# Sharing the softmax row scaling between GpSimd and the Vector engine in the attention loop

A Trainium2 kernel in raw Bass, reviewed for correctness before it was run.

## The reference

~~~python
import numpy as np
import jax
import jax.numpy as jnp
def _softmax(x, axis=-1):
    return jax.nn.softmax(x, axis=axis)
def _gelu(x):
    return jax.nn.gelu(x, approximate=True)
def _silu(x):
    return jax.nn.silu(x)
def _sigmoid(x):
    return jax.nn.sigmoid(x)
def _layernorm(x, axis=-1, eps=1e-05):
    m = jnp.mean(x, axis=axis, keepdims=True)
    v = jnp.var(x, axis=axis, keepdims=True)
    return (x - m) / jnp.sqrt(v + eps)
def _scatter_add(tgt, idx, src, axis=0):
    return tgt.at[idx].add(src)
def _segment_sum(src, seg, n):
    return jax.ops.segment_sum(src, seg, n)
kernel_name = 'mk_prb_d1_jaxref_r8_cccf64'
def setup_inputs(seed: int=0):
    np.random.seed(seed)
    _w = jnp.asarray
    def _L0_attn_setup():
        import jax, jax.numpy as jnp
        import numpy as np
        HIDDEN = 256
        NUM_HEADS = 16
        Q_A_RANK = 192
        KV_A_RANK = 64
        Q_NOPE = 128
        Q_ROPE = 64
        Q_HEAD = Q_NOPE + Q_ROPE
        V_HEAD = 128
        K_PE = Q_ROPE
        ROPE_THETA = 10000.0
        ROPE_SCALE = 1.0
        EPS = 1e-06
        def rms_norm(x, w):
            var = jnp.mean(jnp.square(x), axis=-1, keepdims=True)
            return x * jax.lax.rsqrt(var + EPS) * w
        def rotate_half(x):
            x1, x2 = jnp.split(x, 2, axis=-1)
            return jnp.concatenate([-x2, x1], axis=-1)
        def apply_rotary(x, cos, sin):
            return x * cos + rotate_half(x) * sin
        key = jax.random.key(seed)
        ks = jax.random.split(key, 9)
        def init(k, shape):
            fan_in = shape[0]
            return (jax.random.normal(k, shape, dtype=jnp.float32) / np.sqrt(fan_in)).astype(jnp.float32)
        B, S = (2, 256)
        return {'h': jax.random.normal(ks[0], (B, S, HIDDEN), dtype=jnp.float32), 'w_q_a': init(ks[1], (HIDDEN, Q_A_RANK)), 'g_q_a': jnp.ones((Q_A_RANK,), dtype=jnp.float32), 'w_q_b': init(ks[2], (Q_A_RANK, NUM_HEADS * Q_HEAD)), 'w_kv_a': init(ks[3], (HIDDEN, KV_A_RANK + K_PE)), 'g_kv_a': jnp.ones((KV_A_RANK,), dtype=jnp.float32), 'w_kv_b': init(ks[4], (KV_A_RANK, NUM_HEADS * (Q_NOPE + V_HEAD))), 'w_o': init(ks[5], (NUM_HEADS * V_HEAD, HIDDEN))}
    _L0_attn_in = _L0_attn_setup()
    def _L0_ffn_setup():
        import jax, jax.numpy as jnp
        import numpy as np
        B, S, H = (2, 128, 256)
        E, K, F = (64, 8, 96)
        CAP = 64
        key = jax.random.key(seed)
        k1, k2, k3, k4, k5 = jax.random.split(key, 5)
        scale_h = 1.0 / np.sqrt(H)
        scale_f = 1.0 / np.sqrt(F)
        return {'hidden_states': jax.random.normal(k1, (B, S, H), jnp.float32), 'router_w': jax.random.normal(k2, (E, H), jnp.float32) * scale_h, 'w_gate': jax.random.normal(k3, (E, H, F), jnp.float32) * scale_h, 'w_up': jax.random.normal(k4, (E, H, F), jnp.float32) * scale_h, 'w_down': jax.random.normal(k5, (E, F, H), jnp.float32) * scale_f}
    _L0_ffn_in = _L0_ffn_setup()
    _d = {'L0_attn_h': _L0_attn_in['h'], 'L0_attn_w_q_a': _L0_attn_in['w_q_a'], 'L0_attn_g_q_a': _L0_attn_in['g_q_a'], 'L0_attn_w_q_b': _L0_attn_in['w_q_b'], 'L0_attn_w_kv_a': _L0_attn_in['w_kv_a'], 'L0_attn_g_kv_a': _L0_attn_in['g_kv_a'], 'L0_attn_w_kv_b': _L0_attn_in['w_kv_b'], 'L0_attn_w_o': _L0_attn_in['w_o'], 'L0_ffn_router_w': _L0_ffn_in['router_w'], 'L0_ffn_w_gate': _L0_ffn_in['w_gate'], 'L0_ffn_w_up': _L0_ffn_in['w_up'], 'L0_ffn_w_down': _L0_ffn_in['w_down']}
    _x0 = _d['L0_attn_h']
    _d['L0_attn_h'] = jax.random.normal(jax.random.fold_in(jax.random.key(seed), 1), (4, 512, 256), dtype=_x0.dtype)
    del _x0
    return _d
def reference(L0_attn_h, L0_attn_w_q_a, L0_attn_g_q_a, L0_attn_w_q_b, L0_attn_w_kv_a, L0_attn_g_kv_a, L0_attn_w_kv_b, L0_attn_w_o, L0_ffn_router_w, L0_ffn_w_gate, L0_ffn_w_up, L0_ffn_w_down):
    def _L0_attn_ref(h, w_q_a, g_q_a, w_q_b, w_kv_a, g_kv_a, w_kv_b, w_o):
        import jax, jax.numpy as jnp
        import numpy as np
        HIDDEN = 256
        NUM_HEADS = 16
        Q_A_RANK = 192
        KV_A_RANK = 64
        Q_NOPE = 128
        Q_ROPE = 64
        Q_HEAD = Q_NOPE + Q_ROPE
        V_HEAD = 128
        K_PE = Q_ROPE
        ROPE_THETA = 10000.0
        ROPE_SCALE = 1.0
        EPS = 1e-06
        def rms_norm(x, w):
            var = jnp.mean(jnp.square(x), axis=-1, keepdims=True)
            return x * jax.lax.rsqrt(var + EPS) * w
        def rotate_half(x):
            x1, x2 = jnp.split(x, 2, axis=-1)
            return jnp.concatenate([-x2, x1], axis=-1)
        def apply_rotary(x, cos, sin):
            return x * cos + rotate_half(x) * sin
        B, S, _ = h.shape
        H = NUM_HEADS
        q_a = rms_norm(h @ w_q_a, g_q_a)
        q = (q_a @ w_q_b).reshape(B, S, H, Q_HEAD).transpose(0, 2, 1, 3)
        q_nope, q_pe = (q[..., :Q_NOPE], q[..., Q_NOPE:])
        kv_a = h @ w_kv_a
        kv_nope, k_pe = (kv_a[..., :KV_A_RANK], kv_a[..., KV_A_RANK:])
        kv_nope = rms_norm(kv_nope, g_kv_a)
        kv = (kv_nope @ w_kv_b).reshape(B, S, H, Q_NOPE + V_HEAD).transpose(0, 2, 1, 3)
        k_nope, v = (kv[..., :Q_NOPE], kv[..., Q_NOPE:])
        t = jnp.arange(S, dtype=jnp.float32) / ROPE_SCALE
        inv_freq = 1.0 / ROPE_THETA ** (jnp.arange(0, Q_ROPE, 2, dtype=jnp.float32) / Q_ROPE)
        freqs = t[:, None] * inv_freq[None, :]
        emb = jnp.concatenate([freqs, freqs], axis=-1)
        cos = jnp.cos(emb)[None, None]
        sin = jnp.sin(emb)[None, None]
        q_pe = apply_rotary(q_pe, cos, sin)
        k_pe = apply_rotary(k_pe[:, None, :, :], cos, sin)
        k_pe = jnp.broadcast_to(k_pe, (B, H, S, K_PE))
        q_full = jnp.concatenate([q_nope, q_pe], axis=-1)
        k_full = jnp.concatenate([k_nope, k_pe], axis=-1)
        scale = 1.0 / np.sqrt(Q_HEAD)
        attn = jnp.einsum('bhqd,bhkd->bhqk', q_full, k_full) * scale
        causal = jnp.tril(jnp.ones((S, S), dtype=bool))
        attn = jnp.where(causal[None, None], attn, -jnp.inf)
        attn_weights = jax.nn.softmax(attn, axis=-1)
        out = jnp.einsum('bhqk,bhkd->bhqd', attn_weights, v)
        out = out.transpose(0, 2, 1, 3).reshape(B, S, H * V_HEAD)
        return out @ w_o
    def _L0_ffn_ref(hidden_states, router_w, w_gate, w_up, w_down):
        import jax, jax.numpy as jnp
        import numpy as np
        B, S, H = (2, 128, 256)
        E, K, F = (64, 8, 96)
        CAP = 64
        b, s, h = hidden_states.shape
        T = b * s
        xf = hidden_states.reshape(T, h)
        logits = xf @ router_w.T
        scores = jax.nn.softmax(logits.astype(jnp.float32), axis=-1)
        topk_w, topk_idx = jax.lax.top_k(scores, K)
        topk_w = topk_w / (topk_w.sum(axis=-1, keepdims=True) + 1e-20)
        slot_expert = topk_idx.reshape(-1)
        slot_token = jnp.repeat(jnp.arange(T), K)
        onehot = jax.nn.one_hot(slot_expert, E, dtype=jnp.int32)
        pos = (jnp.cumsum(onehot, axis=0) * onehot).sum(-1) - 1
        valid = pos < CAP
        dest = jnp.where(valid, slot_expert * CAP + pos, E * CAP)
        buf = jnp.zeros((E * CAP + 1, h), xf.dtype).at[dest].set(xf[slot_token])
        xb = buf[:E * CAP].reshape(E, CAP, h)
        gate = jnp.einsum('ech,ehf->ecf', xb, w_gate)
        up = jnp.einsum('ech,ehf->ecf', xb, w_up)
        hmid = jax.nn.silu(gate) * up
        yb = jnp.einsum('ecf,efh->ech', hmid, w_down).reshape(E * CAP, h)
        yb = jnp.concatenate([yb, jnp.zeros((1, h), yb.dtype)], axis=0)
        slot_out = yb[dest] * topk_w.reshape(-1)[:, None].astype(yb.dtype)
        out = jnp.zeros((T, h), yb.dtype).at[slot_token].add(slot_out)
        return out.reshape(b, s, h)
    x = L0_attn_h
    xn = _layernorm(x, axis=-1)
    x = x + _L0_attn_ref(xn, L0_attn_w_q_a, L0_attn_g_q_a, L0_attn_w_q_b, L0_attn_w_kv_a, L0_attn_g_kv_a, L0_attn_w_kv_b, L0_attn_w_o) + _L0_ffn_ref(xn, L0_ffn_router_w, L0_ffn_w_gate, L0_ffn_w_up, L0_ffn_w_down)
    return x
_drawn_inputs = setup_inputs
def setup_inputs(seed=0):
    import zlib
    import numpy as np
    out = dict(_drawn_inputs(seed))
    spreads = {'L0_attn_g_q_a': (1.0, 0.2), 'L0_attn_g_kv_a': (1.0, 0.2)}
    factors = {}
    for name, (base, spread) in spreads.items():
        noise = np.random.default_rng([zlib.crc32(name.encode()), seed]).standard_normal(out[name].shape)
        drawn = base * np.exp(spread * noise) if base else spread * noise
        out[name] = jnp.asarray(drawn.astype(out[name].dtype))
    for name, factor in factors.items():
        out[name] = (out[name] * factor).astype(out[name].dtype)
    return out
~~~

## The kernel before

This version passed the check below.

Parts that the change does not touch are left out, as marked.

~~~python
from contextlib import ExitStack
import concourse.bass as bass
from concourse import mybir
ALU = mybir.AluOpType
ACT = mybir.ActivationFunctionType
AX = mybir.AxisListType
F32 = mybir.dt.float32
F16 = mybir.dt.float16
BF16 = mybir.dt.bfloat16
U32 = mybir.dt.uint32
P = 128
B, S, H = 4, 512, 256
T = B * S
NH, NOPE, ROPE, VD = 16, 128, 64, 128
RQ, RK = 192, 64
E, TOPK, F, CAP = 64, 8, 96, 64
NB = T // P
QB = S // P
HP = NH // 2
NC = H // P
SCALE = float((NOPE + ROPE) ** -0.5)
LN_EPS, RMS_EPS = 1e-5, 1e-6
W_KV, W_RT, W_W = RQ, RQ + RK + ROPE, RQ + RK + ROPE + E
A_DUP, A_KV, A_PE, A_RT, A_W = RQ, RQ + 64, RQ + 64 + RK, RQ + 64 + RK + ROPE, RQ + 64 + RK + ROPE + E
R_WT, R_W = H, H + E
MROWS = T + CAP
C_COS, C_SIN, C_ID, C_KEY, C_OFF, C_SLOT, C_MASK, C_W = 0, 256, 512, 640, 656, 658, 659, 787
IORDER = [3, 2, 1, 0]
UNITS = B * QB
PAIRS = E // 2
ROUNDS = 9
def table():
    import numpy as np
    c = np.zeros((P, C_W), np.float32)
    pos = np.arange(S, dtype=np.float32)
    inv = (1.0 / np.float32(10000.0) ** (np.arange(0, ROPE, 2, dtype=np.float32) / np.float32(ROPE))).astype(np.float32)
    ang = (pos[:, None] * inv[None, :]).astype(np.float32)
    cos, sin = np.cos(ang).astype(np.float32), np.sin(ang).astype(np.float32)
    for i in range(QB):
        rows = slice(i * P, (i + 1) * P)
        c[:, C_COS + i * 64:C_COS + (i + 1) * 64] = np.concatenate([cos[rows], cos[rows]], 1)
        c[:, C_SIN + i * 64:C_SIN + (i + 1) * 64] = np.concatenate([-sin[rows], sin[rows]], 1)
    p = np.arange(P)
    c[:, C_ID:C_ID + P] = np.eye(P)
    c[:, C_KEY:C_KEY + NB] = T - (p[:, None] + P * np.arange(NB)[None, :])
    c[:, C_OFF + 1] = np.where(p < CAP, 0, MROWS)
    c[:, C_SLOT] = p % CAP
    c[:, C_MASK:C_MASK + P] = np.where(p[None, :] > p[:, None], -1e30, 0.0)
    return c
def mla_moe_kernel(nc, h, w_q_a, g_q_a, w_q_b, w_kv_a, g_kv_a, w_kv_b, w_o, router_w, w_gate, w_up,
                   w_down, consts, out):
    x_d = h.rearrange("b (i p) n -> p (b i) n", p=P)
    out_d = out.rearrange("b (i p) n -> p (b i) n", p=P)
    rows_d = nc.dram_tensor("token_rows", [T + CAP, R_W], F32, kind="Internal").ap()
    first_d = nc.dram_tensor("first_tokens", [E, CAP], F32, kind="Internal").ap()
    moe_d = nc.dram_tensor("moe_sums", [2 * MROWS, H], F32, kind="Internal").ap()
    with ExitStack() as ctx:
        def sb(name, shape, dt):
            return ctx.enter_context(nc.sbuf_tensor(name, shape, dt))
        def sem(name):
            return ctx.enter_context(nc.semaphore(name))
        qreg = sb("queries", [P, B * HP * 2 * 2 * S], F16)
        Q = qreg[:, :].rearrange("p (b h s l q) -> p b h s l q", b=B, h=HP, s=2, l=2)
        KT = sb("keys_t", [P, 2, T], F16)
        V = sb("values", [P, NB, RK], F32)
        WVO = sb("w_values_out", [P, 2, HP, H], F16)
# ... lines 67 to 70 left out
        KM = sb("first_of_halves", [P, 8 * ROUNDS + CAP], F32)
        EIGHT = sb("eight_keys", [P, 8], F32)
        K64 = sb("first_of_all", [E, CAP], F32)
        KX = sb("first_by_slot", [P, PAIRS], F32)
        ROWNO = sb("slot_rows", [P, PAIRS], F32)
        EMPTY = sb("slot_empty", [P, PAIRS], F32)
# ... lines 77 to 87 left out
        WKV = room(NH * 256).rearrange("p (h n) -> p h n", h=NH)
        WO = room(NH * H).rearrange("p (h n) -> p h n", h=NH)
        AL = room(NB * A_W).rearrange("p (j n) -> p j n", n=A_W)
        wa_at = at[0]
        WA = room(NC * W_W).rearrange("p (c n) -> p c n", c=NC)
# ... lines 93 to 107 left out
        WT = [KT[:, n, :].bitcast(F32)[:, 0:320] for n in range(2)]
        LR, SEL, EX = (x_sb.rearrange("p j n -> p (j n)")[:, i * NB * E:(i + 1) * NB * E]
                            .rearrange("p (j e) -> p j e", e=E) for i in range(3))
        SELK = LR.rearrange("p (j a) e -> p j a e", a=2)
        assert wa_at + NC * W_W + H >= wa_at + T // 2 and wa_at >= 3 * HP * 2 * S
        KEYT = early[:, wa_at:wa_at + T // 2]
        ROPA, ROPB = (xnT[:, 0, i * NB * E:(i + 1) * NB * E].rearrange("p (j e) -> p j e", e=E) for i in range(2))
        KR = xnT[:, 1, :].rearrange("p (j n) -> p j n", n=P)
# ... lines 116 to 118 left out
        WCOL = [wcol[:, n:n + 1] for n in range(2)]
# ... lines 120 to 127 left out
        QA = lot(4 * T // 2).bitcast(F16).rearrange("p (k t) -> p k t", k=4)
        QR = [lot(512).rearrange("p (h n) -> p h n", h=4) for _ in range(2)]
        RT = [lot(256).rearrange("p (h n) -> p h n", h=4) for _ in range(2)]
        rows_at = at[0]
        ROWS = lot(NB * R_W).rearrange("p (j n) -> p j n", n=R_W)
        at[0] = 0
        PR = [lot(2 * S).rearrange("p (s k) -> p s k", s=2) for _ in range(4)]
        PT = [lot(2 * S).rearrange("p (s k) -> p s k", s=2) for _ in range(2)]
        XB = [xb0[:, :], lot(R_W)]
        Y = [lot(H) for _ in range(2)]
        XBT = lot(H).rearrange("p (c n) -> p c n", c=NC)
        EG, D1, RG, GR, HM = (lot(F) for _ in range(5))
        HMT = lot(P)
        assert at[0] <= rows_at
        at[0] = rows_at
        QR += [work[:, rows_at + 3840 + 512 * n:rows_at + 4352 + 512 * n].rearrange("p (h n) -> p h n", h=4)
               for n in range(2)]
        RT += [work[:, rows_at + 3328 + 256 * n:rows_at + 3584 + 256 * n].rearrange("p (h n) -> p h n", h=4)
               for n in range(2)]
        WGU = []
        WD = []
        for _ in range(4):
            WGU.append(lot(2 * 2 * NC * F).rearrange("p (e g n) -> p e g n", e=2, g=2))
            WD.append(lot(2 * H).rearrange("p (e n) -> p e n", e=2))
        at[0] = 0
        MA, MB, XR, OUT = ([lot(H) for _ in range(4)] for _ in range(4))
        nmax = small[:, 0:8].rearrange("p (g s) -> p g s", s=2)
        sums = small[:, 8:16].rearrange("p (g s) -> p g s", s=2)
        rinv = small[:, 16:24].rearrange("p (g s) -> p g s", s=2)
        bank = ctx.enter_context(nc.psum_tensor("psum", [P, 8, 512], F32))
        s_cst, s_wa, s_g, s_whead, s_wo = (sem(n) for n in ("s_cst", "s_wa", "s_g", "s_whead", "s_wo"))
        s_x = [sem(f"s_x{g}") for g in range(QB)]
        s_zrow, s_rowsd, s_moe0 = sem("s_zrow"), sem("s_rowsd"), sem("s_moe0")
        s_dv, s_dvr = sem("s_dve_step"), sem("s_dve_route")
        s_var, s_sd, s_xn, s_xt, s_xte = (sem(n) for n in ("s_var", "s_sd", "s_xn", "s_xt", "s_xte"))
        s_rt, s_rte, s_a, s_al, s_ssq = (sem(n) for n in ("s_rt", "s_rte", "s_a", "s_al", "s_ssq"))
        s_kss, s_rv, s_rsd, s_rr, s_qan = (sem(n) for n in ("s_kss", "s_rv", "s_rsd", "s_rr", "s_qan"))
        s_cb, s_wt, s_wte, s_cmb, s_vo = (sem(n) for n in ("s_cb", "s_wt", "s_wte", "s_cmb", "s_vo"))
        s_hic, s_loc, s_hivo, s_lovo, s_pehi, s_pelo = (
            sem(n) for n in ("s_hic", "s_loc", "s_hivo", "s_lovo", "s_pehi", "s_pelo"))
        s_warm = sem("s_warm")
        s_ropk, s_den, s_rowsw = sem("s_ropk"), sem("s_den"), sem("s_rowsw")
        s_v, s_kr, s_kt, s_khi, s_klo = (sem(n) for n in ("s_v", "s_kr", "s_kt", "s_khi", "s_klo"))
        s_qa, s_qahi, s_qalo = sem("s_qa"), sem("s_qahi"), sem("s_qalo")
        s_sub, s_ex, s_sel, s_selk, s_selt, s_key = (
            sem(n) for n in ("s_sub", "s_ex", "s_sel", "s_selk", "s_selt", "s_key"))
        s_tk, s_first, s_firstd, s_kx, s_no = (sem(n) for n in ("s_tk", "s_first", "s_firstd", "s_kx", "s_no"))
        s_proj, s_ropa, s_cos, s_rope, s_nope, s_qt, s_qhi, s_qlo = (
            sem(n) for n in ("s_proj", "s_ropa", "s_cos", "s_rope", "s_nope", "s_qt", "s_qhi", "s_qlo"))
        s_sc, s_max, s_exp, s_rin = (sem(n) for n in ("s_sc", "s_max", "s_exp", "s_rin"))
        s_nrm = [sem(f"s_nrm{s}") for s in range(2)]
        s_pt = [sem(f"s_pt{s}") for s in range(2)]
        s_pte = [sem(f"s_pte{s}") for s in range(2)]
        s_pv, s_ohi, s_olo = sem("s_pv"), sem("s_ohi"), sem("s_olo")
        s_w = [sem(f"s_w{q}") for q in range(4)]
        s_xb = [sem(f"s_xb{q}") for q in range(2)]
        s_wc = [sem(f"s_wc{q}") for q in range(2)]
        s_f, s_xbt, s_eg, s_hd, s_hm, s_hmt, s_y, s_add = (
            sem(n) for n in ("s_f", "s_xbt", "s_eg", "s_hd", "s_hm", "s_hmt", "s_y", "s_add"))
        s_base, s_bl, s_fin, s_o = sem("s_base"), [sem(f"s_bl{n}") for n in range(4)], sem("s_fin"), sem("s_o")
        s_out = [sem(f"s_out{n}") for n in range(4)]
        block = ctx.enter_context(nc.Block())
        def unit(u):
            return u // QB, IORDER[u % QB]
        def heads(a, n=NH):
            return a.rearrange("p (h n) -> p h n", h=n)
        def after(eng, semaphore, value):
            if not isinstance(value, int) or value > 0:
                eng.wait_ge(semaphore, value)
        def one(i):
            return bass.ds(i, 1)
        @block.sync
        def _(sp):
            for g in range(QB):
                sp.dma_start(x_sb[:, 4 * g:4 * g + 4, :], x_d[:, 4 * g:4 * g + 4, :]).then_inc(s_x[g], 16)
                if g == 0:
                    sp.dma_start(cst[:, :], consts[:, 0:C_MASK]).then_inc(s_cst, 16)
                    sp.dma_start(late_c, consts[:, C_MASK:C_W]).then_inc(s_cst, 16)
            sp.dma_start(WQ0.rearrange("p h n -> p (h n)"), w_q_b[0:P, :]).then_inc(s_whead, 16)
            sp.dma_start(WQ1.rearrange("p h n -> p (h n)")[0:RQ - P, :], w_q_b[P:RQ, :]).then_inc(s_whead, 16)
            sp.dma_start(WKV.rearrange("p h n -> p (h n)")[0:RK, :], w_kv_b).then_inc(s_whead, 16)
            sp.dma_start(WO, w_o.rearrange("(h v) n -> v h n", v=VD)).then_inc(s_wo, 16)
            sp.wait_ge(s_zrow, 1)
            sp.dma_start(rows_d[T:T + CAP, :], zrow[0:CAP, :]).then_inc(s_rowsd, 16)
            sp.dma_start(moe_d.rearrange("(a p) n -> p a n", p=P),
                         zrow[:, 0:H].unsqueeze(1).broadcast_to([P, 2 * MROWS // P, H])).then_inc(s_moe0, 16)
            rows_v = rows_d[0:T, :].rearrange("(j p) n -> p j n", p=P)
            sp.wait_ge(s_xn, QB)
# ... lines 216 to 258 left out
            sp.wait_ge(s_add, 16 * PAIRS)
            sp.wait_ge(s_pv, UNITS * HP)
            moe_v = [moe_d[a * MROWS:a * MROWS + T, :].rearrange("(j p) n -> p j n", p=P) for a in range(2)]
            def load_base(n, j):
# ... lines 263 to 279 left out
        def _(pool):
# ... lines 281 to 283 left out
            cosk, sink = (cst[:, c:c + 256].rearrange("p (i n) -> p i n", i=QB).unsqueeze(1)
                          .broadcast_to([P, B, QB, ROPE]) for c in (C_COS, C_SIN))
            pool.wait_ge(s_al, NB)
            pool.tensor_tensor(ROPA.rearrange("p (b i) n -> p b i n", i=QB), kpe, cosk, ALU.mult).then_inc(s_ropk, 1)
            for n in range(2):
                o = 32 * n
                pool.tensor_tensor(ROPB.rearrange("p (b i) n -> p b i n", i=QB)[:, :, :, o:o + 32],
                                   kpe[:, :, :, 32 - o:64 - o], sink[:, :, :, o:o + 32], ALU.mult).then_inc(s_ropk, 1)
            pool.wait_ge(s_ropk, 3)
            pool.tensor_tensor(KR[:, :, RK:P], ROPA, ROPB, ALU.add).then_inc(s_kr, 1)
            pool.wait_ge(s_rr, 1)
            for j in range(NB):
                pool.tensor_scalar(AL[:, j, 0:A_KV], AL[:, j, 0:A_KV], rr[:, 0, j:j + 1], 1.0, ALU.mult,
                                   ALU.mult).then_inc(s_qan, 1)
            pool.wait_ge(s_sel, 1)
            for n in range(2):
                a = slice(8 * n, 8 * n + 8)
                pool.tensor_tensor(SELK[:, :, n, :], SEL[:, a, :], cst[:, C_KEY + 8 * n:C_KEY + 8 * n + 8].unsqueeze(2)
                                   .broadcast_to([P, 8, E]), ALU.mult).then_inc(s_selk, 1)
            pool.wait_ge(s_den, 1)
            pool.tensor_tensor(ROWS[:, :, R_WT:R_W], EX, den[:, 0, :].unsqueeze(2).broadcast_to([P, NB, E]),
                               ALU.mult).then_inc(s_rowsw, 1)
            def meet(cell):
                pool.tensor_tensor(small[0:1, 32 + cell:33 + cell], cst[0:1, 0:1], cst[0:1, 0:1], ALU.add)
            def fetch(q, p):
                pool.wait_ge(s_no, p + 1)
                after(pool, s_y, p - 1)
                meet(8 + q)
                pool.indirect_dma_start(XB[q % 2], None, rows_d,
                                        bass.IndirectOffsetOnAxis(idx[:, 2 * q:2 * q + 1], 0),
                                        bounds_check=T + CAP - 1).then_inc(s_xb[q % 2], 16)
            def norm(g, u):
                _, i = unit(u % UNITS)
                nk = (i + 1) * P
                pool.wait_ge(s_rin, g + 1)
                meet(u % 4)
                for s in range(2):
                    t = PR[u % 4][:, s, 0:nk]
                    pool.tensor_scalar(t, t, rinv[:, u % 4, s:s + 1], 1.0, ALU.mult, ALU.mult).then_inc(s_nrm[s], 1)
            def add_rows(q, p):
                pool.wait_ge(s_y, p + 1)
                after(pool, s_add, p * 16)
                meet(4 + q)
                pool.indirect_dma_start(moe_d, bass.IndirectOffsetOnAxis(idx[:, 2 * q + 1:2 * q + 2], 0), Y[q % 2], None,
                                        bounds_check=2 * MROWS - 1, compute_op=ALU.add).then_inc(s_add, 16)
            def rope(g, m):
                i = (m // 4) % QB
                qr = QR[m % 4][:, :, 64:P]
                pool.wait_ge(s_nope, g + 1)
                cos = cst[:, C_COS + i * 64:C_COS + (i + 1) * 64].unsqueeze(1).broadcast_to([P, 4, ROPE])
                pool.tensor_tensor(qr, qr, cos, ALU.mult).then_inc(s_cos, 1)
                pool.wait_ge(s_cos, g + 1)
                pool.tensor_tensor(qr, qr, RT[m % 4], ALU.add).then_inc(s_rope, 1)
            with pool.Fori(0, B - 1) as b:
                for m in range(16):
                    rope(b * 16 + m, m)
            for m in range(16):
                if m == 15:
                    pool.wait_ge(s_rowsd, 48)
                    fetch(0, 0)
                rope((B - 1) * 16 + m, m)
            for u in range(2):
                norm(u, u)
            pool.wait_ge(s_qt, 4 * NB)
            fetch(1, 1)
            pool.wait_ge(s_moe0, 16)
            def step(hp, last):
                for u in range(UNITS):
                    g = hp * UNITS + u
                    q = u // 4
                    if not last or u + 2 < UNITS:
                        norm(g + 2, u + 2)
                    if u % 4 == 0 and not (last and q == 3) and not (isinstance(hp, int) and hp == 0 and q == 0):
# ... lines 357 to 372 left out
        def _(act):
# ... lines 374 to 472 left out
            def exps(g, u):
                _, i = unit(u % UNITS)
                nk = (i + 1) * P
                act.wait_ge(s_max, g + 1)
                for s in range(2):
                    ins = act.activation(PR[u % 4][:, s, 0:nk], bank[:, 2 * (u % 2) + s, 0:nk], ACT.Exp,
                                         bias=nmax[:, u % 4, s:s + 1], accum_out=sums[:, u % 4, s:s + 1])
                ins.then_inc(s_exp, 1)
            def pt_out(g, u):
                _, i = unit(u % UNITS)
                nk = (i + 1) * P
                act.wait_ge(s_pt[1], g + 1)
                act.activation(PT[u % 2][:, 1, 0:nk], bank[:, 5, 0:nk], ACT.Copy).then_inc(s_pte[1], 1)
            def o_high(g, hp, u):
                b, i = unit(u)
                act.wait_ge(s_pv, g + 1)
                act.activation(Q[:, b, one(hp), 0, 0, i * P:(i + 1) * P].rearrange("p a q -> p (a q)"),
# ... lines 490 to 514 left out
            def attend(hp, last):
                for u in range(UNITS):
                    g = hp * UNITS + u
                    if u > 0:
                        o_high(g - 1, hp, u - 1)
                    experts(g, hp, u)
                    if not last or u + 2 < UNITS:
                        exps(g + 2, u + 2)
                    if not last or u + 1 < UNITS:
                        pt_out(g + 1, u + 1)
                o_high(hp * UNITS + UNITS - 1, hp, UNITS - 1)
            attend(0, False)
            with act.Fori(1, HP - 1) as hp:
# ... lines 528 to 530 left out
        def _(dve):
# ... lines 532 to 536 left out
            def statistics(g):
# ... lines 538 to 543 left out
                link(ins)
                dve.tensor_scalar(ve[:, 4 * g:4 * g + 4], mv[:, 4 * g:4 * g + 4, 1], LN_EPS, None, ALU.add)\
                    .then_inc(s_var, 1)
            def rsqrt(y, root, v, t):
                link(dve.reciprocal(y, root))
                link(dve.tensor_tensor(t, y, y, ALU.mult))
                link(dve.tensor_tensor(t, t, v, ALU.mult))
                link(dve.tensor_scalar(t, t, -0.5, 1.5, ALU.mult, ALU.add))
                return dve.tensor_tensor(y, y, t, ALU.mult)
            def normalise(g):
                dve.wait_ge(s_sd, g + 1)
                a = slice(4 * g, 4 * g + 4)
                link(rsqrt(rs[:, a], sd[:, a], ve[:, a], nt[:, a]))
                for j in range(4 * g, 4 * g + 4):
                    ins = dve.tensor_scalar(ROWS[:, j, 0:H], x_sb[:, j, :], mv[:, j, 0:1], rs[:, j:j + 1],
                                            ALU.subtract, ALU.mult)
                ins.then_inc(s_xn, 1)
            statistics(0)
# ... lines 562 to 568 left out
            dve.wait_ge(s_g, 48)
            dve.tensor_scalar(gs[:, 0:1], gq[:, 0:1], SCALE, None, ALU.mult).then_inc(s_cb, 1)
            dve.tensor_scalar(gs[0:64, 1:2], gq[0:64, 1:2], SCALE, None, ALU.mult).then_inc(s_cb, 1)
            for j in range(NB):
                dve.wait_ge(s_al, j + 1)
                dve.max(M8[:, j, :], AL[:, j, A_RT:A_W])
                ins = dve.tensor_tensor_reduce(out=kv_junk, in0=AL[:, j, A_KV:A_PE], in1=AL[:, j, A_KV:A_PE],
                                               scale=1.0, scalar=0.0, op0=ALU.mult, op1=ALU.add,
                                               accum_out=ssq[:, 1, j:j + 1])
                link(ins)
            dve.wait_ge(s_ssq, NB)
            dve.tensor_scalar(rv[:, 0, :], ssq[:, 0, :], 1.0 / RQ, RMS_EPS, ALU.mult, ALU.add).then_inc(s_rv, 1)
            dve.tensor_scalar(rv[:, 1, :], ssq[:, 1, :], 1.0 / RK, RMS_EPS, ALU.mult, ALU.add).then_inc(s_rv, 1)
            for j in range(NB):
                ins = dve.match_replace(LR[:, j, :], M8[:, j, :], AL[:, j, A_RT:A_W], -3e38)
# ... lines 584 to 587 left out
            def low_scaled(dst, src, scale, high):
                return dve.scalar_tensor_tensor(out=dst, in0=src, scalar=scale, in1=high, op0=ALU.mult,
                                                op1=ALU.subtract)
            def values_out_low(n):
# ... lines 592 to 603 left out
            for j in range(NB):
                ins = dve.scalar_tensor_tensor(out=V[:, j, :], in0=AL[:, j, A_KV:A_PE], scalar=rr[:, 1, j:j + 1],
                                               in1=gkv, op0=ALU.mult, op1=ALU.mult)
            ins.then_inc(s_v, 1)
            values_out_low(1)
# ... lines 609 to 622 left out
            link(dve.tensor_reduce(den[:, 0, :], EX, AX.X, ALU.add))
            link(dve.tensor_tensor(EX, EX, SEL, ALU.mult))
            values_out_low(5)
            link(dve.tensor_reduce(den[:, 1, :], EX, AX.X, ALU.add))
            link(dve.scalar_tensor_tensor(out=den[:, 2, :], in0=den[:, 0, :], scalar=1e-20, in1=den[:, 1, :],
                                          op0=ALU.mult, op1=ALU.add))
            dve.reciprocal(den[:, 0, :], den[:, 2, :]).then_inc(s_den, 1)
            values_out_low(6)
# ... lines 631 to 643 left out
            def rotate(g, m):
# ... lines 645 to 650 left out
                dve.tensor_tensor(RT[m % 4].rearrange(halves, a=2), pe.rearrange(halves, a=2)[:, :, ::-1, :],
                                  sin.rearrange(halves, a=2), ALU.mult).then_inc(s_ropa, 1)
            def q_low(g, b, m):
                dve.wait_ge(s_qhi, g + 1)
# ... lines 655 to 657 left out
            def first_of_halves(n, half):
                after(dve, s_tk, 3 * n + half)
                dve.tensor_copy(small[0:1, 48 + half:49 + half], cst[0:1, 0:1])
                if half == 0:
                    dve.max(EIGHT[:, :], KEYT).then_inc(s_tk, 1)
                else:
                    dve.match_replace(KEYT, EIGHT[:, :], KEYT, 0.0).then_inc(s_tk, 1)
                    dve.tensor_copy(KM[:, bass.ds(n * 8, 8)], EIGHT[:, :]).then_inc(s_tk, 1)
# ... lines 666 to 672 left out
                    dve.wait_ge(s_first, n + 1)
                    dve.match_replace(KM[0:E, :], K64[:, 8 * n:8 * n + 8], KM[0:E, :], 0.0).then_inc(s_tk, 1)
            def row_numbers():
                dve.wait_ge(s_kx, 32)
                dve.tensor_scalar(EMPTY[:, :], KX[:, :], 0.0, cst[:, C_SLOT:C_SLOT + 1], ALU.is_equal, ALU.mult)
                link(dve.tensor_scalar(ROWNO[:, :], KX[:, :], -1.0, float(T), ALU.mult, ALU.add))
                link(dve.tensor_tensor(ROWNO[:, :], ROWNO[:, :], EMPTY[:, :], ALU.add))
            def indices(q, p):
                after(dve, s_add, (p - 3) * 16)
                dve.tensor_tensor(idx[:, 2 * q:2 * q + 2], ROWNO[:, one(p)].broadcast_to([P, 2]),
                                  cst[:, C_OFF:C_OFF + 2], ALU.add).then_inc(s_no, 1)
            def queries(b, last):
                for m in range(16):
                    g = b * 16 + m
                    if not last or m + 2 < 16:
                        rotate(g + 2, m + 2)
                    if m > 0:
                        q_low(g - 1, b, m - 1)
                    if not last and m % 5 in (1, 3):
                        first_of_halves(b * 3 + m // 5, m % 5 // 2)
                    if last and m < 8:
                        first_of_all(m)
                    if last and m == 11:
                        row_numbers()
                        for q in range(2):
                            indices(q, q)
                if last:
                    row_max(0, 0)
                q_low(b * 16 + 15, b, 15)
            def row_max(g, u):
                _, i = unit(u % UNITS)
                dve.wait_ge(s_sc, g + 1)
                x = 2 * (u % 2)
                dve.tensor_reduce(nmax[:, u % 4, :], bank[:, x:x + 2, 0:(i + 1) * P], AX.X, ALU.max, negate=True)\
                    .then_inc(s_max, 1)
            def recip(g, u):
                dve.wait_ge(s_exp, g + 1)
                dve.reciprocal(rinv[:, u % 4, :], sums[:, u % 4, :]).then_inc(s_rin, 1)
            def pt_out(g, u):
                _, i = unit(u % UNITS)
                nk = (i + 1) * P
                dve.wait_ge(s_pt[0], g + 1)
                dve.tensor_copy(PT[u % 2][:, 0, 0:nk], bank[:, 4, 0:nk]).then_inc(s_pte[0], 1)
            def o_low(g, hp, u):
                b, i = unit(u)
                dve.wait_ge(s_ohi, g + 1)
                o = [Q[:, b, one(hp), 0, l, i * P:(i + 1) * P].rearrange("p a q -> p (a q)") for l in range(2)]
                dve.tensor_tensor(o[1], bank[:, 6, 0:P], o[0], ALU.subtract).then_inc(s_olo, 1)
            def experts(g, hp, u, last):
                q, f = u // 4, u % 4
                p = hp * 4 + q
                if f == 0:
                    after(dve, s_add, p * 16 - 16)
                    if not (last and q == 3) and not (isinstance(hp, int) and hp == 0 and q == 0):
                        indices((q + 1) % 4, p + 1)
                if f == 1:
                    dve.wait_ge(s_eg, p + 1)
                    dve.tensor_scalar(D1, EG, 1.0, None, ALU.add).then_inc(s_hd, 1)
                    dve.wait_ge(s_hd, p * 3 + 1)
                    dve.reciprocal(RG, D1).then_inc(s_hd, 1)
                    dve.wait_ge(s_hd, p * 3 + 2)
                    dve.tensor_tensor(GR, bank[:, 7, 0:F], RG, ALU.mult).then_inc(s_hd, 1)
                    dve.wait_ge(s_hd, p * 3 + 3)
                    dve.tensor_tensor(HM, bank[:, 7, F:2 * F], GR, ALU.mult).then_inc(s_hm, 1)
                if f == 3:
                    dve.wait_ge(s_f, g + 1)
                    dve.wait_ge(s_wc[q % 2], (hp * 2 + q // 2) * 32 + 32)
                    dve.tensor_scalar(Y[q % 2], bank[:, 7, 0:H], WCOL[q % 2], None, ALU.mult).then_inc(s_y, 1)
            dve.wait_ge(s_rowsd, 48)
            rotate(0, 0)
            rotate(1, 1)
            dve.wait_ge(s_key, 1)
            queries(0, False)
            with dve.Fori(1, B - 1) as b:
                queries(b, False)
# ... lines 748 to 753 left out
            def attend(hp, last):
                for u in range(UNITS):
                    g = hp * UNITS + u
                    if u > 0:
                        o_low(g - 1, hp, u - 1)
                    experts(g, hp, u, last)
                    if not last or u + 3 < UNITS:
                        row_max(g + 3, u + 3)
                    if not last or u + 2 < UNITS:
                        recip(g + 2, u + 2)
                    if not last or u + 1 < UNITS:
                        pt_out(g + 1, u + 1)
                o_low(hp * UNITS + UNITS - 1, hp, UNITS - 1)
            attend(0, False)
            with dve.Fori(1, HP - 1) as hp:
# ... lines 769 to 782 left out
        def _(pe):
# ... lines 784 to 848 left out
            def qa_t(m):
                g, c = m // 2, m % 2
                if m < 4:
                    pe.wait_ge(s_klo, m + 1)
                else:
                    pe.wait_ge(s_qalo, m - 3)
                for n in range(4):
                    a0 = 0 if c == 0 else P
                    ins = pe.transpose(bank[:, 4 + m % 4, n * P:(n + 1) * P], AL[:, 4 * g + n, a0:a0 + P], ident)
                ins.then_inc(s_qa, 1)
# ... lines 859 to 868 left out
                n = m % 4
                after(pe, s_nope, g - 3)
                w = [WC0[:, 0, n * S:(n + 1) * S], WC0[:, 1, n * S:(n + 1) * S], WC1[:, n * S:(n + 1) * S]]
                for k, (a, c) in enumerate(((0, 0), (0, 1), (1, 0), (2, 2), (3, 2))):
                    x = QA[:, a, bass.ds(j * P, P)]
                    ins = pe.matmul(bank[:, n, :], x, w[c], start=(k == 0), stop=(k == 4))
                ins.then_inc(s_proj, 1)
            def q_t(g, m):
                pe.wait_ge(s_rope, g + 1)
                after(pe, s_qlo, g - 3)
                for k in range(4):
                    ins = pe.transpose(bank[:, 4 + m % 4, k * P:(k + 1) * P], QR[m % 4][:, k, :], ident)
                ins.then_inc(s_qt, 1)
            def queries(b, last):
                for m in range(16):
                    g = b * 16 + m
                    if not last or m + 3 < 16:
                        project(g + 3, b if m + 3 < 16 else b + 1, (m + 3) % 16)
                    if last and m == 15:
                        pe.wait_ge(s_nope, 4 * NB)
                        for u in range(2):
                            scores(u, 0, u)
                    q_t(g, m)
            def scores(g, hp, u):
                b, i = unit(u)
                nk = (i + 1) * P
                after(pe, s_exp, g - 1)
                for s in range(2):
                    o = bank[:, 2 * (u % 2) + s, :]
                    q = [Q[:, b, one(hp), s, l, i * P:nk].rearrange("p a q -> p (a q)") for l in range(2)]
                    k = [KT[:, l, b * S:b * S + nk] for l in range(2)]
                    pe.matmul(o[:, 0:nk], q[0], k[0], start=True, stop=False)
                    pe.matmul(o[:, 0:nk], q[0], k[1], start=False, stop=False)
                    pe.matmul(o[:, 0:nk], q[1], k[0], start=False, stop=False)
                    ins = pe.matmul(o[:, i * P:nk], identb[:, :], maskb[:, :], start=False, stop=True)
                ins.then_inc(s_sc, 1)
            def probs_t(g, u):
                _, i = unit(u)
                for s in range(2):
                    pe.wait_ge(s_nrm[s], g + 1)
                    after(pe, s_pte[s], g)
                    for k in range(i + 1):
                        ins = pe.transpose(bank[:, 4 + s, k * P:(k + 1) * P], PR[u % 4][:, s, k * P:(k + 1) * P], ident)
                    ins.then_inc(s_pt[s], 1)
            def values(g, u):
                b, i = unit(u)
                for s in range(2):
                    pe.wait_ge(s_pte[s], g + 1)
                after(pe, s_olo, g)
                for k in range(i + 1):
                    for s in range(2):
                        ins = pe.matmul(bank[64 * s:64 * s + 64, 6, 0:P], V[:, b * QB + k, :],
                                        PT[u % 2][:, s, k * P:(k + 1) * P], start=(k == 0), stop=(k == i))
                ins.then_inc(s_pv, 1)
            def experts(g, hp, u):
                q, f = u // 4, u % 4
                p = hp * 4 + q
                if f == 0:
                    pe.wait_ge(s_xb[q % 2], (hp * 2 + q // 2) * 16 + 16)
                    after(pe, s_y, p)
                    for c in range(NC):
                        ins = pe.transpose(bank[:, 7, c * P:(c + 1) * P], XB[q % 2][:, c:H:NC], ident)
                if f == 1:
                    pe.wait_ge(s_xbt, p + 1)
                    pe.wait_ge(s_w[q], hp * 48 + 48)
                    for c in range(NC):
                        for e in range(2):
                            r = 64 * e
                            ins = pe.matmul(bank[r:r + 64, 7, 0:2 * F].rearrange("p (g n) -> p g n", g=2),
                                            XBT[:, c, r:r + 64], WGU[q][:, e, :, c * F:(c + 1) * F],
                                            start=(c == 0), stop=(c == NC - 1))
                if f == 2:
                    pe.wait_ge(s_hm, p + 1)
                    ins = pe.transpose(bank[0:F, 7, 0:P], HM, ident)
                if f == 3:
                    pe.wait_ge(s_hmt, p + 1)
                    for e in range(2):
                        r = 64 * e
                        ins = pe.matmul(bank[r:r + 64, 7, 0:H], HMT[0:F, r:r + 64], WD[q][0:F, e, :], start=True,
                                        stop=True)
                ins.then_inc(s_f, 1)
            pe.wait_ge(s_cb, 2)
            pe.wait_ge(s_lovo, HP)
            pe.wait_ge(s_pelo, 2)
            pe.wait_ge(s_qalo, 2)
            project(0, 0, 0)
            project(1, 0, 1)
            for m in range(2, 2 * QB):
                qa_t(m)
            pe.wait_ge(s_key, 1)
            project(2, 0, 2)
            pe.wait_ge(s_qalo, 2 * QB)
            queries(0, False)
            with pe.Fori(1, B - 1) as b:
                queries(b, False)
            queries(B - 1, True)
            pe.wait_ge(s_qlo, 4 * NB)
            scores(2, 0, 2)
            probs_t(0, 0)
            def attend(hp, last):
                for u in range(UNITS):
                    g = hp * UNITS + u
                    experts(g, hp, u)
                    if not last or u + 3 < UNITS:
                        scores(g + 3, hp if u + 3 < UNITS else hp + 1, (u + 3) % UNITS)
                    if not last or u + 1 < UNITS:
                        probs_t(g + 1, (u + 1) % UNITS)
                    values(g, u)
            attend(0, False)
            with pe.Fori(1, HP - 1) as hp:
                attend(hp, False)
            attend(HP - 1, True)
            def project_out(b, n):
                after(pe, s_o, b * 4 + n - 3)
                for hp in range(HP):
                    o = [Q[:, one(b), hp, 0, l, n * P:(n + 1) * P].rearrange("p a q -> p (a q)") for l in range(2)]
                    for k, (x, w) in enumerate(((0, 0), (0, 1), (1, 0))):
                        ins = pe.matmul(bank[:, n, 0:H], o[x], WVO[:, w, hp, :], start=(hp == 0 and k == 0),
                                        stop=(hp == HP - 1 and k == 2))
                ins.then_inc(s_fin, 1)
            pe.wait_ge(s_exp, UNITS * HP)
            pe.wait_ge(s_olo, UNITS * HP)
            for n in range(4):
                project_out(0, n)
            with pe.Fori(1, B) as b:
                for n in range(4):
                    project_out(b, n)
_INS = ['L0_attn_h', 'L0_attn_w_q_a', 'L0_attn_g_q_a', 'L0_attn_w_q_b', 'L0_attn_w_kv_a', 'L0_attn_g_kv_a',
        'L0_attn_w_kv_b', 'L0_attn_w_o', 'L0_ffn_router_w', 'L0_ffn_w_gate', 'L0_ffn_w_up', 'L0_ffn_w_down']
_OUTS = [((B, S, H), 'float32')]
def kernel(**inputs):
    import numpy as _np
    import concourse.bacc as _bacc
    from concourse import mybir as _mybir
    from concourse.bass_utils import run_bass_kernel_spmd as _run
    nc = _bacc.Bacc("TRN2", target_bir_lowering=False, num_devices=1)
    arrays, args = {}, []
    for name in _INS:
        a = _np.ascontiguousarray(inputs[name])
        arrays[f"in_{name}_dram"] = a
        args.append(nc.dram_tensor(f"in_{name}_dram", a.shape, _mybir.dt.from_np(a.dtype), kind="ExternalInput").ap())
    arrays["constants_dram"] = table()
    args.append(nc.dram_tensor("constants_dram", (P, C_W), F32, kind="ExternalInput").ap())
    for i, (shape, dtype) in enumerate(_OUTS):
        dt = _mybir.dt.from_np(_np.dtype(dtype))
        args.append(nc.dram_tensor(f"out_{i}_dram", shape, dt, kind="ExternalOutput").ap())
# ... lines 1015 to 1019 left out
~~~

## The change

The softmax probabilities of each attention unit were scaled by their reciprocal row sums entirely on GpSimd, one instruction per head of the pair. For the two shorter query blocks, listed in `DVE_NORM = (0, 1)`, the second head's scaling moves to the Vector engine, directly after the reciprocal it needs. A new semaphore `s_nrmv` counts those Vector scalings. The TensorE transposes choose the semaphore and the value to wait for from the unit's place in its group of four.

~~~diff
--- before.py
+++ after.py
@@ -26,8 +26,9 @@
 MROWS = T + CAP
 C_COS, C_SIN, C_ID, C_KEY, C_OFF, C_SLOT, C_MASK, C_W = 0, 256, 512, 640, 656, 658, 659, 787
 IORDER = [3, 2, 1, 0]
 UNITS = B * QB
+DVE_NORM = (0, 1)
 PAIRS = E // 2
 ROUNDS = 9
 def table():
     import numpy as np
@@ -175,8 +176,9 @@
         s_proj, s_ropa, s_cos, s_rope, s_nope, s_qt, s_qhi, s_qlo = (
             sem(n) for n in ("s_proj", "s_ropa", "s_cos", "s_rope", "s_nope", "s_qt", "s_qhi", "s_qlo"))
         s_sc, s_max, s_exp, s_rin = (sem(n) for n in ("s_sc", "s_max", "s_exp", "s_rin"))
         s_nrm = [sem(f"s_nrm{s}") for s in range(2)]
+        s_nrmv = sem("s_nrmv")
         s_pt = [sem(f"s_pt{s}") for s in range(2)]
         s_pte = [sem(f"s_pte{s}") for s in range(2)]
         s_pv, s_ohi, s_olo = sem("s_pv"), sem("s_ohi"), sem("s_olo")
         s_w = [sem(f"s_w{q}") for q in range(4)]
@@ -316,9 +318,9 @@
                 _, i = unit(u % UNITS)
                 nk = (i + 1) * P
                 pool.wait_ge(s_rin, g + 1)
                 meet(u % 4)
-                for s in range(2):
+                for s in range(1 if i in DVE_NORM else 2):
                     t = PR[u % 4][:, s, 0:nk]
                     pool.tensor_scalar(t, t, rinv[:, u % 4, s:s + 1], 1.0, ALU.mult, ALU.mult).then_inc(s_nrm[s], 1)
             def add_rows(q, p):
                 pool.wait_ge(s_y, p + 1)
@@ -705,10 +707,15 @@
                 x = 2 * (u % 2)
                 dve.tensor_reduce(nmax[:, u % 4, :], bank[:, x:x + 2, 0:(i + 1) * P], AX.X, ALU.max, negate=True)\
                     .then_inc(s_max, 1)
             def recip(g, u):
+                _, i = unit(u % UNITS)
                 dve.wait_ge(s_exp, g + 1)
                 dve.reciprocal(rinv[:, u % 4, :], sums[:, u % 4, :]).then_inc(s_rin, 1)
+                if i in DVE_NORM:
+                    t = PR[u % 4][:, 1, 0:(i + 1) * P]
+                    dve.wait_ge(s_rin, g + 1)
+                    dve.tensor_scalar(t, t, rinv[:, u % 4, 1:2], None, ALU.mult).then_inc(s_nrmv, 1)
             def pt_out(g, u):
                 _, i = unit(u % UNITS)
                 nk = (i + 1) * P
                 dve.wait_ge(s_pt[0], g + 1)
@@ -901,12 +908,18 @@
                     pe.matmul(o[:, 0:nk], q[0], k[1], start=False, stop=False)
                     pe.matmul(o[:, 0:nk], q[1], k[0], start=False, stop=False)
                     ins = pe.matmul(o[:, i * P:nk], identb[:, :], maskb[:, :], start=False, stop=True)
                 ins.then_inc(s_sc, 1)
-            def probs_t(g, u):
+            def probs_t(g, u, four):
                 _, i = unit(u)
+                done = sum(n in DVE_NORM for n in IORDER[:u % 4 + 1])
                 for s in range(2):
-                    pe.wait_ge(s_nrm[s], g + 1)
+                    if s == 0:
+                        pe.wait_ge(s_nrm[0], g + 1)
+                    elif i in DVE_NORM:
+                        pe.wait_ge(s_nrmv, four * len(DVE_NORM) + done)
+                    else:
+                        pe.wait_ge(s_nrm[1], four * (4 - len(DVE_NORM)) + u % 4 + 1 - done)
                     after(pe, s_pte[s], g)
                     for k in range(i + 1):
                         ins = pe.transpose(bank[:, 4 + s, k * P:(k + 1) * P], PR[u % 4][:, s, k * P:(k + 1) * P], ident)
                     ins.then_inc(s_pt[s], 1)
@@ -963,17 +976,17 @@
                 queries(b, False)
             queries(B - 1, True)
             pe.wait_ge(s_qlo, 4 * NB)
             scores(2, 0, 2)
-            probs_t(0, 0)
+            probs_t(0, 0, 0)
             def attend(hp, last):
                 for u in range(UNITS):
                     g = hp * UNITS + u
                     experts(g, hp, u)
                     if not last or u + 3 < UNITS:
                         scores(g + 3, hp if u + 3 < UNITS else hp + 1, (u + 3) % UNITS)
                     if not last or u + 1 < UNITS:
-                        probs_t(g + 1, (u + 1) % UNITS)
+                        probs_t(g + 1, (u + 1) % UNITS, hp * 4 + (u + 1) // 4)
                     values(g, u)
             attend(0, False)
             with pe.Fori(1, HP - 1) as hp:
                 attend(hp, False)
~~~

## The check

The check is the build for the chip, then a run in the instruction-level simulator with its race detector on. The run must end, and the outputs must be finite and agree with the reference within bounds. The ways it can end:

A. it passes
B. a data race: two accesses to the same memory (SBUF, PSUM or DRAM) that nothing orders, a PSUM bank conflict among them
C. a semaphore race: a wait that different increments can meet, or an increment or clear that is not ordered with a wait and can change what the wait sees
D. deadlock or hang: instructions wait on each other for ever, whether the build finds the cycle, the simulator stops, or the run times out
E. NaN or inf turns up in an output or on the way
F. wrong values: finite, but they differ from the reference by more than the check allows
G. a read of memory that was never written or still holds another tile's data, or an access out of bounds
H. the build refuses the kernel: no space, an operand or instruction that the hardware rules do not allow, or a check of the builder such as low-precision accumulation
I. the chip stops the program with an error

## The review, before the run

**Semaphore counts.** This is the riskiest part, because `s_nrm[1]` no longer advances once per unit. `IORDER = [3, 2, 1, 0]`, so `u % 4` of 0, 1, 2, 3 means `i` of 3, 2, 1, 0. GpSimd increments `s_nrm[1]` for the first two of each four, and the Vector engine increments `s_nrmv` for the last two.

In `probs_t`, `done` is 0, 0, 1, 2.
- `s_nrm[1]` waits are `four*2 + 1` and `four*2 + 2`.
- `s_nrmv` waits are `four*2 + 1` and `four*2 + 2`.

Each equals the ordinal of the unit's own increment.

The call passes `hp * 4 + (u + 1) // 4`. At `u = 15` this is `hp*4 + 4` with unit 0, the first group of the next head pair, so the `s_nrm[1]` wait is `(hp+1)*8 + 1`, which is correct. The last unit, g = 127, has `four = 31` and waits `s_nrmv >= 64`; eight head pairs times four batches times two gives 64. The last `s_nrm[1]` wait is also 64. `s_nrm[0]` still advances on every unit, and its wait stays `g + 1`. The first call, `probs_t(0, 0, 0)`, waits `s_nrm[1] >= 1`.

**Who calls what.** `recip(g + 2, u + 2)` and `norm(g + 2, u + 2)` both reduce by `u % UNITS`, and 16 is a multiple of four, so both engines agree on `i`. Units 0 and 1 have `i` of 3 and 2, so the start-up calls do no Vector scaling. The last trip covers units up to 15 under `u + 2 < UNITS`.

**Vector scaling, inputs.** `PR[u % 4][:, 1]` is written by ScalarE's second activation, which carries `s_exp`; `recip` has waited for `s_exp >= g + 1`. `rinv` is written by the preceding reciprocal on the same engine, and `dve.wait_ge(s_rin, g + 1)` closes that read-after-write. The Trainium skill's VectorE page says exactly this case, a per-partition scalar just written by the same engine, reads stale without a semaphore. Only the Vector engine increments `s_rin`.

**Vector scaling, output.** TensorE waits on `s_nrmv` before transposing head 1. GpSimd touches only head 0's columns for these units, so the two in-place scalings are disjoint.

**Reuse of `PR`.** `exps(g + 4)` waits `s_max`, which follows `row_max(g + 4)`, which follows `scores(g + 4)`. TensorE issues those scores at iteration g + 1, after `probs_t(g + 1)`, so unit g has been transposed. The Vector scaling of g also precedes `row_max(g + 4)` in its own queue.

**Reuse of `rinv`.** `recip(g + 4)` follows `s_exp >= g + 5`, which stands behind the same chain. TensorE had by then waited for GpSimd's scaling of g on `s_nrm[0]`, and on `s_nrm[1]` where GpSimd still does head 1.

**Tail aliasing.** `MA`, `MB`, `XR` and `OUT` overlay `PR`. Sync waits `s_pv` for `UNITS * HP` before loading them, and the last `values` follows every scaling wait.

**Deadlock.** The only new Vector wait is on its own reciprocal, already issued. TensorE already depended on that `recip` through GpSimd's `s_rin` wait, so no new cycle arises.

**Instruction legality.** `tensor_scalar` with a pointer scalar and `None` already appears for `Y[q % 2]`, also after a register-valued wait. The nested expression `(hp*4 + c)*2 + d` resembles the existing `(hp * 2 + q // 2) * 32 + 32`. One semaphore is added, and the visible list is below the 256 on the core, of which some are reserved.

**In-place fp32 multiply.** The VectorE page warns about partial overlap in the two-port mode; here source and destination are identical. The port lock shared with GpSimd can cost time but not values.

**Numerics.** GpSimd multiplied by `rinv` and then by 1.0. The Vector form drops the 1.0 and gives the same product.

**Least trusted place.** The split `s_nrm[1]` and `s_nrmv` targets across the `hp` boundary deserve the least trust. An omitted line that still expected `s_nrm[1]` to reach `g + 1` would hang. Every visible user of it is updated.

Chances: A 93%, B 2%, C 1%, D 1.5%, E 0.3%, F 1%, G 0.2%, H 0.8%, I 0.2%.

Forecast: A

## The result

The version passed the check.

## An earlier try

An earlier version of this change failed with a semaphore race:

~~~text
SemaphoreRace: DVE (I-3102) increments semaphore 176:s_nrm1 from 2 to 3 and is not ordered after PE (I-5222)'s wait for it >= 2, which can be met by Pool (I-622) (incremented it to 2) and also by this update: on hardware the wait may pass after either.
~~~

From that version to this one:

~~~diff
--- before.py
+++ after.py
@@ -171,18 +171,19 @@
         s_v, s_kr, s_kt, s_khi, s_klo = (sem(n) for n in ("s_v", "s_kr", "s_kt", "s_khi", "s_klo"))
         s_qa, s_qahi, s_qalo = sem("s_qa"), sem("s_qahi"), sem("s_qalo")
         s_sub, s_ex, s_sel, s_selk, s_selt, s_key = (
             sem(n) for n in ("s_sub", "s_ex", "s_sel", "s_selk", "s_selt", "s_key"))
         s_tk, s_first, s_firstd, s_kx, s_no = (sem(n) for n in ("s_tk", "s_first", "s_firstd", "s_kx", "s_no"))
         s_proj, s_ropa, s_cos, s_rope, s_nope, s_qt, s_qhi, s_qlo = (
             sem(n) for n in ("s_proj", "s_ropa", "s_cos", "s_rope", "s_nope", "s_qt", "s_qhi", "s_qlo"))
         s_sc, s_max, s_exp, s_rin = (sem(n) for n in ("s_sc", "s_max", "s_exp", "s_rin"))
         s_nrm = [sem(f"s_nrm{s}") for s in range(2)]
+        s_nrmv = sem("s_nrmv")
         s_pt = [sem(f"s_pt{s}") for s in range(2)]
         s_pte = [sem(f"s_pte{s}") for s in range(2)]
         s_pv, s_ohi, s_olo = sem("s_pv"), sem("s_ohi"), sem("s_olo")
         s_w = [sem(f"s_w{q}") for q in range(4)]
         s_xb = [sem(f"s_xb{q}") for q in range(2)]
         s_wc = [sem(f"s_wc{q}") for q in range(2)]
         s_f, s_xbt, s_eg, s_hd, s_hm, s_hmt, s_y, s_add = (
             sem(n) for n in ("s_f", "s_xbt", "s_eg", "s_hd", "s_hm", "s_hmt", "s_y", "s_add"))
         s_base, s_bl, s_fin, s_o = sem("s_base"), [sem(f"s_bl{n}") for n in range(4)], sem("s_fin"), sem("s_o")
@@ -707,19 +708,19 @@
                 dve.tensor_reduce(nmax[:, u % 4, :], bank[:, x:x + 2, 0:(i + 1) * P], AX.X, ALU.max, negate=True)\
                     .then_inc(s_max, 1)
             def recip(g, u):
                 _, i = unit(u % UNITS)
                 dve.wait_ge(s_exp, g + 1)
                 dve.reciprocal(rinv[:, u % 4, :], sums[:, u % 4, :]).then_inc(s_rin, 1)
                 if i in DVE_NORM:
                     t = PR[u % 4][:, 1, 0:(i + 1) * P]
                     dve.wait_ge(s_rin, g + 1)
-                    dve.tensor_scalar(t, t, rinv[:, u % 4, 1:2], None, ALU.mult).then_inc(s_nrm[1], 1)
+                    dve.tensor_scalar(t, t, rinv[:, u % 4, 1:2], None, ALU.mult).then_inc(s_nrmv, 1)
             def pt_out(g, u):
                 _, i = unit(u % UNITS)
                 nk = (i + 1) * P
                 dve.wait_ge(s_pt[0], g + 1)
                 dve.tensor_copy(PT[u % 2][:, 0, 0:nk], bank[:, 4, 0:nk]).then_inc(s_pte[0], 1)
             def o_low(g, hp, u):
                 b, i = unit(u)
                 dve.wait_ge(s_ohi, g + 1)
                 o = [Q[:, b, one(hp), 0, l, i * P:(i + 1) * P].rearrange("p a q -> p (a q)") for l in range(2)]
@@ -902,22 +903,28 @@
                 for s in range(2):
                     o = bank[:, 2 * (u % 2) + s, :]
                     q = [Q[:, b, one(hp), s, l, i * P:nk].rearrange("p a q -> p (a q)") for l in range(2)]
                     k = [KT[:, l, b * S:b * S + nk] for l in range(2)]
                     pe.matmul(o[:, 0:nk], q[0], k[0], start=True, stop=False)
                     pe.matmul(o[:, 0:nk], q[0], k[1], start=False, stop=False)
                     pe.matmul(o[:, 0:nk], q[1], k[0], start=False, stop=False)
                     ins = pe.matmul(o[:, i * P:nk], identb[:, :], maskb[:, :], start=False, stop=True)
                 ins.then_inc(s_sc, 1)
-            def probs_t(g, u):
+            def probs_t(g, u, four):
                 _, i = unit(u)
+                done = sum(n in DVE_NORM for n in IORDER[:u % 4 + 1])
                 for s in range(2):
-                    pe.wait_ge(s_nrm[s], g + 1)
+                    if s == 0:
+                        pe.wait_ge(s_nrm[0], g + 1)
+                    elif i in DVE_NORM:
+                        pe.wait_ge(s_nrmv, four * len(DVE_NORM) + done)
+                    else:
+                        pe.wait_ge(s_nrm[1], four * (4 - len(DVE_NORM)) + u % 4 + 1 - done)
                     after(pe, s_pte[s], g)
                     for k in range(i + 1):
                         ins = pe.transpose(bank[:, 4 + s, k * P:(k + 1) * P], PR[u % 4][:, s, k * P:(k + 1) * P], ident)
                     ins.then_inc(s_pt[s], 1)
             def values(g, u):
                 b, i = unit(u)
                 for s in range(2):
                     pe.wait_ge(s_pte[s], g + 1)
                 after(pe, s_olo, g)
@@ -964,27 +971,27 @@
             pe.wait_ge(s_key, 1)
             project(2, 0, 2)
             pe.wait_ge(s_qalo, 2 * QB)
             queries(0, False)
             with pe.Fori(1, B - 1) as b:
                 queries(b, False)
             queries(B - 1, True)
             pe.wait_ge(s_qlo, 4 * NB)
             scores(2, 0, 2)
-            probs_t(0, 0)
+            probs_t(0, 0, 0)
             def attend(hp, last):
                 for u in range(UNITS):
                     g = hp * UNITS + u
                     experts(g, hp, u)
                     if not last or u + 3 < UNITS:
                         scores(g + 3, hp if u + 3 < UNITS else hp + 1, (u + 3) % UNITS)
                     if not last or u + 1 < UNITS:
-                        probs_t(g + 1, (u + 1) % UNITS)
+                        probs_t(g + 1, (u + 1) % UNITS, hp * 4 + (u + 1) // 4)
                     values(g, u)
             attend(0, False)
             with pe.Fori(1, HP - 1) as hp:
                 attend(hp, False)
             attend(HP - 1, True)
             def project_out(b, n):
                 after(pe, s_o, b * 4 + n - 3)
                 for hp in range(HP):
                     o = [Q[:, one(b), hp, 0, l, n * P:(n + 1) * P].rearrange("p a q -> p (a q)") for l in range(2)]
~~~

## Which parts matter

Each of these was run through the same check:

- the change without its part at lines 709 to 711 (from `dve.wait_ge(s_exp, g + 1)`) of the kernel before: deadlocked ("DeadlockException: Deadlock detected! / simulate(): machine quiescent with 29 timeline(s) still parked — deadlock: /   core 0 I-1676: parked on SemWait { wait: SyncWait { sync_type: semaphore, id: 179, ant_name: Some("s_pt1"), wait_mode: sem_ge_imm, wait_value: Some(3), wait_reg: None }, receive_overhead_ns: 8 }")

## Why

The change moves one of two in-place scalings to another engine for half the units. Passing depends on TensorE knowing, per unit, which engine finishes head 1.

**One producer per semaphore.** The earlier try decides this point. It did the same Vector scaling but ended it with `.then_inc(s_nrm[1], 1)`, while GpSimd incremented the same semaphore for the other units, and TensorE waited `pe.wait_ge(s_nrm[s], g + 1)`. The total was right: one increment per unit. The order between the two engines was not fixed.

The message reports DVE raising `s_nrm1` from 2 to 3, not ordered after a PE wait for 2 that Pool met. In the code, the wait for 2 is unit 1's. GpSimd does unit 1 (`i` = 2) and the Vector engine does unit 2 (`i` = 1).

Vector's increment for unit 2 waits for `s_exp` and its own reciprocal, not for GpSimd's scaling of unit 1. `recip(2, 2)` does stand behind `row_max(3, 3)`, but on TensorE the scores of units 2 and 3 both precede unit 1's `probs_t`, so unit 2 can run ahead. Were Vector first, the count would reach 2 with unit 1's head 1 unscaled.

The passing version gives Vector its own `s_nrmv`. Each of `s_nrm[1]` and `s_nrmv` now has one producer that works in program order, so a value names a particular unit.

**The targets.** With `IORDER = [3, 2, 1, 0]`, `done` is 0, 0, 1, 2 within a group of four.
- `four * (4 - len(DVE_NORM)) + u % 4 + 1 - done` gives `2*four + 1` and `2*four + 2` for GpSimd's units.
- `four * len(DVE_NORM) + done` gives the same pair for Vector's units.
- At `u = 15`, `(u + 1) // 4` is 4, so `four` is `(hp + 1) * 4`, the first group of the next head pair.
- Wrapping the unit before the division would leave `hp * 4`, whose targets are already met, and TensorE could transpose probabilities not yet scaled (not run).

**The increment and its wait belong together.** The run without the part in `recip` deadlocked. In code order, TensorE's `probs_t` for unit 2 comes first to `pe.wait_ge(s_nrmv, ...)` with value 1, ahead of the head 1 transposes that carry `s_pt[1]`. With no Vector scaling, nothing increments `s_nrmv`. ScalarE's `pt_out(2, 2)` then waits for `s_pt[1]` to reach 3, as the printed timeline `s_pt1`, value 3, shows. So ScalarE waits for TensorE, and TensorE waits for an increment that no line makes. The message prints only one of 29 parked timelines, so the TensorE half is read from the code.

**Same-engine hazard.** `rinv` is written by the reciprocal and used at once as a per-partition scalar. `dve.wait_ge(s_rin, g + 1)` separates the two, and only Vector increments `s_rin`. Leaving it out was not run.

**Reuse.** GpSimd writes only head 0's half of `PR` for these units, so the two scalings are disjoint. The next writer of a `PR` slot is `exps(g + 4)`, behind `s_max`, then `s_sc`, then the TensorE matmuls that follow unit g's transposes. The same chain protects `rinv` and orders both scalings before their slot is written again.

**Not settled.** No run varies the group targets, removes the `s_rin` wait, or measures whether the split is faster.

## On a chip

A pass in the simulator does not show that the split saves time: the Trainium skill's SBUF page says GpSimd and a Vector instruction in a two-port mode exclude each other on a shared port pair, and an fp32 `tensor_scalar` from SBUF to SBUF can enter that mode. The same-engine read of `rinv` is guarded in the code by the wait on `s_rin`. No chip run is shown.

## The review in hindsight

The forecast was right. The deciding step was "GpSimd increments `s_nrm[1]` for the first two of each four, and the Vector engine increments `s_nrmv` for the last two", followed by "Each equals the ordinal of the unit's own increment." The figures for the boundary at `u = 15` and for the final waits of 64 hold.

One real gap remains. The review treats the semaphores as a matter of counts and never says that an ordinal identifies a unit here because a single engine increments each semaphore. The earlier try also had one increment per unit on a shared `s_nrm[1]` and still raced. The place it trusted least, the targets across the `hp` boundary, is a fair choice, but the need for a separate `s_nrmv` deserved a sentence of its own. The deadlock paragraph looked only for cycles; the run without the `recip` part shows a wait whose increment is missing, which the count check covers.

## What to carry to other kernels

When work is split between two engines, check that each semaphore a consumer waits on has one incrementing engine whose increments come in program order (DMA completions need not), or that the wait takes the total of all its increments, or that something orders the increments against the waits. For a wait that takes only part of the total, a correct total is not enough, because the other engine's increment can meet the wait early. After giving the new producer its own semaphore, recompute each wait as that producer's own ordinal, across every loop boundary, and confirm that every new wait has its increment.
